# A change to a kernel

A Trainium2 kernel in raw Bass. Each change is traced through the code before it is run; then its result is given, and at the end why.

## The inputs

From the reference program:

~~~python
kernel_name = 'mk_adj_resnorm_d2_adj_r2_d7da6c'
~~~

The reference program's inputs, by name, type and shape:

~~~text
x: float32 [128, 64, 384]
adj: float32 [128, 64, 64]
L0_gnn_wq: float32 [384, 384]
L0_gnn_bq: float32 [384]
L0_gnn_wk: float32 [384, 384]
L0_gnn_bk: float32 [384]
L0_gnn_wv: float32 [384, 384]
L0_gnn_bv: float32 [384]
L0_gnn_wo: float32 [384, 384]
L0_gnn_bo: float32 [384]
L0_gnn_w1: float32 [384, 1536]
L0_gnn_b1: float32 [1536]
L0_gnn_w2: float32 [1536, 384]
L0_gnn_b2: float32 [384]
L0_gnn_alpha1: float32 [384]
L0_gnn_gamma1: float32 [384]
L0_gnn_alpha2: float32 [384]
L0_gnn_gamma2: float32 [384]
L1_gnn_Wq: float32 [384, 384]
L1_gnn_Wk: float32 [384, 384]
L1_gnn_Wv: float32 [384, 384]
L1_gnn_bv: float32 [384]
L1_gnn_Wo: float32 [384, 384]
L1_gnn_bo: float32 [384]
~~~

## The kernel

This version passes the check below. Parts that the changes do not touch are left out, as marked.

~~~python
from contextlib import ExitStack
import concourse.bass as bass
from concourse import mybir
F32 = mybir.dt.float32
F32R = mybir.dt.float32r
ALU = mybir.AluOpType
ACT = mybir.ActivationFunctionType
AX_X = mybir.AxisListType.X
P = 128
GRAPHS, NODES, D = 128, 64, 384
TOKENS = GRAPHS * NODES
TILES = 2
GROUP = TILES * P
GB = GROUP // NODES
NG = TOKENS // GROUP
KT = D // P
H0, H1 = 8, 12
DH0, DH1 = D // H0, D // H1
F = 1536
FC = F // P
FP = FC // 2
RING = 3
# ... lines 23 to 25 left out
N_TURNED = TILES * P // 32
# ... lines 27 to 35 left out
BLOCKS1, SPAN1 = head_blocks(H1)
NB0, NB1 = len(BLOCKS0), len(BLOCKS1)
# ... lines 38 to 44 stand in the diff
    with ExitStack() as ctx:
        def sb(name, shape, dt=F32):
            return ctx.enter_context(nc.sbuf_tensor(name, shape, dt))
        bank = [ctx.enter_context(nc.psum_tensor(f"a_bank{i}", [P, 512], F32)) for i in range(8)]
# ... lines 49 to 52 left out
        W = {n: [sb(f"a_{n}_{s}", [P, tall[n], wide[n]], F32R) for s in ("hi", "lo")] for n in ("w1", "w2")}
# ... lines 54 to 56 left out
        rows = {n: sb(f"a_{n}", [P, D]) for n in ("bo", "alpha1", "gamma1", "b2", "alpha2", "gamma2")}
        bv = sb("a_bv", [P, D])
        mask = sb("a_mask", [P, NB0])
# ... lines 60 to 66 stand in the diff
                 ("z", TILES * D), ("blocks", TILES * D)]
# ... lines 68 to 74 stand in the diff
        q = v["q"].rearrange("p (k n) -> p k n", k=KT)
# ... lines 76 to 79 left out
        prob = v["p"].rearrange("p (t c) -> p t c", t=TILES)
# ... lines 81 to 89 stand in the diff
        ssq1, ssq2, ssq3 = (sb(f"a_ssq{i}", [P, TILES]) for i in (1, 2, 3))
# ... lines 91 to 97 stand in the diff
            sem(n) for n in ("p_stored", "pt_loaded", "ctx_stored", "ctxt_loaded", "x1_stored", "x1t_loaded"))
        v_swapped = [sem(f"v_swapped{t}") for t in range(TILES)]
        pairs_zeroed, ones_set = sem("pairs_zeroed"), sem("ones_set")
        qk_mm, v_mm, s_mm, pv_mm, o_mm, f1_mm, f2_mm = (
            sem(n) for n in ("qk_mm", "v_mm", "s_mm", "pv_mm", "o_mm", "f1_mm", "f2_mm"))
        w_hi, xt_hi, q_done, x1t_hi, silu_done, hid_hi, exp_done, pt_done, ctxt_hi, sq1_done, sq2_done, sq3_done = (
            sem(n) for n in ("w_hi", "xt_hi", "q_done", "x1t_hi", "silu_done", "hid_hi", "exp_done",
                             "pt_done", "ctxt_hi", "sq1_done", "sq2_done", "sq3_done"))
        w_lo, kbias_set, xt_lo, k_done, x1t_lo, v_done, hid_lo, biased, maxed, shifted, rden_done, ctx_done = (
            sem(n) for n in ("w_lo", "kbias_set", "xt_lo", "k_done", "x1t_lo", "v_done", "hid_lo", "biased", "maxed",
                             "shifted", "rden_done", "ctx_done"))
        ctxt_lo, y1_done, x1_scaled, x1_done, y2_done, z_scaled, z_done, mean_done, x2_done, res_done = (
            sem(n) for n in ("ctxt_lo", "y1_done", "x1_scaled", "x1_done", "y2_done", "z_scaled", "z_done",
                             "mean_done", "x2_done", "res_done"))
# ... lines 112 to 116 left out
        ms1_done, ms2_done, ms3_done = (sem(f"ms{i}_done") for i in (1, 2, 3))
        SLOT = KT * D
# ... lines 119 to 122 left out
        next_pieces = [(n, next_w[m], attn_W[n], 0, KT, start["k_blocks"] + i * SLOT)
# ... lines 124 to 130 stand in the diff
        w1_hi, w1_lo, w2_hi, w2_lo = (sem(n) for n in ("w1_hi", "w1_lo", "w2_hi", "w2_lo"))
        next_loaded = [sem(f"next_loaded{i}") for i in range(4)]
        next_hi, next_lo = sem("next_hi"), sem("next_lo")
# ... lines 134 to 144 left out
        def halves(piece, s):
# ... lines 146 to 153 stand in the diff
                wait(sp, xt_lo, g)
                sp.dma_start(xt_raw.rearrange("p (k n) -> p k n", k=KT), xT[g]).then_inc(xt_loaded, 16)
            def load_adj(g):
                wait(sp, biased, TILES * g)
                sp.dma_start(adj_in[:], adj[g]).then_inc(adj_loaded, 16)
            def load_x(g):
                wait(sp, y1_done, TILES * g)
                sp.dma_start(x_bo, x[g]).then_inc(x_loaded, 16)
# ... lines 162 to 169 left out
            def store_p(g, t):
                sp.wait_ge(p_turned, TILES * g + t + 1)
                for s in range(P // 32):
                    sp.dma_start(scratch["p"][s, t], prob[32 * s:32 * s + 32, t, :].rearrange("p (u c) -> p u c", u=4)).then_inc(
                        p_stored, 16)
# ... lines 175 to 184 left out
            def load_ctxt(g):
                sp.wait_ge(ctx_stored, 16 * N_TURNED * (g + 1))
                sp.dma_start(turned_raw, scratch["ctxt"]).then_inc(ctxt_loaded, 16)
            def store_x1(g, t):
                sp.wait_ge(x1_turned, TILES * g + t + 1)
# ... lines 190 to 196 stand in the diff
            def store_x2t(g):
                for t in range(TILES):
                    sp.wait_ge(z_turned, TILES * g + t + 1)
                    store_blocks(z_blocks, x2T[g], t, x2t_stored)
# ... lines 201 to 213 stand in the diff
                rows_of = w["w1"].rearrange("(m k i) c -> m i k c", k=KT, i=32)
                for m in range(4):
                    sp.dma_start(w1_slots[i % len(w1_slots)][32 * m:32 * m + 32],
                                 rows_of[m][:, :, 512 * i:512 * i + 512]).then_inc(w1_loaded[i % len(w1_slots)], 16)
            def load_w2(which):
                for i in which:
                    if i >= len(w2_slots):
                        sp.wait_ge(w2_lo, i - len(w2_slots) + 1)
                    sp.dma_start(w2_slots[i % len(w2_slots)], w["w2"][i * P:(i + 1) * P, :]).then_inc(
                        w2_loaded[i % len(w2_slots)], 16)
# ... lines 224 to 230 left out
            for dst, name in ((bq, "bq"), (bk, "bk"), (mask, "mask0")):
                sp.dma_start(dst[:], w[name]).then_inc(early_loaded, 16)
            load_piece(sp, pieces[WV], w_loaded[WV], by_block=False)
            load_row(bv, "bv", early_loaded)
            load_row(rows["bo"], "bo", early_loaded)
            load_adj(0)
            load_xt(1)
# ... lines 238 to 248 stand in the diff
                    sp.wait_ge(ones_set, 1)
# ... lines 250 to 255 left out
                if nxt:
# ... lines 257 to 276 stand in the diff
                if late:
# ... lines 278 to 290 stand in the diff
            step(2, late=False)
# ... lines 292 to 302 left out
        def _(pe):
# ... lines 304 to 308 left out
            def qk(g):
                pe.wait_ge(xt_lo, g + 1)
# ... lines 311 to 317 stand in the diff
                    for s, (n, m) in enumerate(QK[u]):
                        for k in range(KT):
                            r = mm3(A[u][:, s * GROUP:(s + 1) * GROUP],
                                    [W[n][j][:, k, m * P:(m + 1) * P] for j in range(2)],
                                    [xt[j][:, k, :] for j in range(2)], k == 0, k == KT - 1)
                    r.then_inc(qk_mm, 1)
            def values(g, t):
                if isinstance(g, int) and g == 0:
# ... lines 326 to 331 stand in the diff
                    r = mm3(V_BANK[t][:, 0:D], [xt[j][:, k, t * P:(t + 1) * P] for j in range(2)],
                            [W["wv"][j][:, k, :] for j in range(2)], k == 0, k == KT - 1)
                r.then_inc(v_mm, 1)
            def pv(g, t, new):
                pe.wait_ge(pt_done, TILES * g + t + 1)
                pe.wait_ge(v_swapped[t], 32 * (g + 1))
                pe.wait_ge(v_kept, TILES * g + t + 1)
                if t == 0:
# ... lines 340 to 345 stand in the diff
                    for s in range(2):
# ... lines 347 to 367 left out
            def attn_out(g, t, new):
                if isinstance(g, int) and g == 0:
                    pe.wait_ge(w_lo, WO + 1)
# ... lines 371 to 376 stand in the diff
                    r = mm3(OUT_BANK[t][:, 0:D], [ctx_t[j][:, k, t * P:(t + 1) * P] for j in range(2)],
                            [W["wo"][j][:, k, :] for j in range(2)], k == 0, k == KT - 1)
                r.then_inc(o_mm, 1)
            def ffn1(f, p, new):
                if p == 0:
                    if isinstance(f, int) and f == 0:
# ... lines 383 to 389 stand in the diff
                    m = 2 * p + s
                    for k in range(KT):
                        r = mm3(A[p % 3][:, s * GROUP:(s + 1) * GROUP],
# ... lines 393 to 408 left out
            def step(g, new=True, nxt=True, back=True, ffn=True):
# ... lines 410 to 412 left out
                        pv(b, t, new)
# ... lines 414 to 439 stand in the diff
            for t in range(TILES):
                values(0, t)
# ... lines 442 to 451 left out
        def _(act):
# ... lines 453 to 455 left out
            def w1_high(i):
                act.wait_ge(w1_loaded[i % len(w1_slots)], 64 * (i // len(w1_slots) + 1))
                act.activation(W["w1"][0][:, :, 512 * i:512 * i + 512], w1_slots[i % len(w1_slots)], ACT.Copy).then_inc(w1_hi, 1)
            def w2_high(which):
                for i in which:
                    act.wait_ge(w2_loaded[i % len(w2_slots)], 16 * (i // len(w2_slots) + 1))
                    act.activation(W["w2"][0][:, i, :], w2_slots[i % len(w2_slots)], ACT.Copy).then_inc(w2_hi, 1)
            def split_x(g):
                act.wait_ge(xt_loaded, 16 * (g + 1))
                wait(act, v_mm, TILES * g)
                act.activation(xt[0][:].rearrange("p k n -> p (k n)"), xt_raw, ACT.Copy).then_inc(xt_hi, 1)
            def take_q(g, u):
# ... lines 468 to 485 left out
            def exp(g, t):
# ... lines 487 to 489 left out
                dst = pt[:, t, :].rearrange("p (r q h j) -> p r h q j", r=2, q=2, j=32)
# ... lines 491 to 493 left out
            def take_pt(g, t):
# ... lines 495 to 499 left out
                r.then_inc(pt_done, 1)
            def ctxt_high(g):
                act.wait_ge(ctxt_loaded, 16 * (g + 1))
                wait(act, o_mm, TILES * g)
                act.activation(ctx_t[0][:].rearrange("p k (n j) -> p k n j", j=32),
                               turned_raw.rearrange("p (n k j) -> p k n j", k=KT, j=32), ACT.Copy).then_inc(ctxt_hi, 1)
            def x1t_high(g):
# ... lines 507 to 513 stand in the diff
                    act.wait_ge(w2_lo, FC)
# ... lines 515 to 537 left out
            act.wait_ge(early_loaded, 16 * N_EARLY)
            act.wait_ge(kbias_set, 1)
# ... lines 540 to 555 stand in the diff
                        exp(g, t)
                if first:
# ... lines 558 to 584 stand in the diff
                    high(next_pieces[2], next_loaded[2], 64, next_hi)
                    high(next_pieces[3], next_loaded[3], 16, next_hi)
# ... lines 587 to 605 stand in the diff
            step(3)
            with act.Fori(4, NG - 1) as g:
                step(g)
            step(NG - 1, nxt=False)
# ... lines 610 to 613 left out
        def _(dve):
            def low(piece, hi, count, done):
                dve.wait_ge(hi, count)
                dve.tensor_tensor(halves(piece, 1), stage(piece),
                                  halves(piece, 0).bitcast(F32), ALU.subtract).then_inc(done, 1)
            def w2_low(which):
                for i in which:
                    dve.wait_ge(w2_hi, i + 1)
                    dve.tensor_tensor(W["w2"][1][:, i, :], w2_slots[i % len(w2_slots)], W["w2"][0][:, i, :].bitcast(F32),
                                      ALU.subtract).then_inc(w2_lo, 1)
            def split_x(g):
                dve.wait_ge(xt_hi, g + 1)
                dve.tensor_tensor(xt[1][:].rearrange("p k n -> p (k n)"), xt_raw,
                                  xt[0][:].bitcast(F32).rearrange("p k n -> p (k n)"), ALU.subtract).then_inc(xt_lo, 1)
            def take_k(g):
                dve.wait_ge(qk_mm, 3 * g + 1)
                wait(dve, s_mm, TILES * g)
                for k in (1, 2):
                    for b in range(*SPAN0[k][:2]):
                        r = dve.tensor_scalar(k_blocks[:, :, b, :],
# ... lines 634 to 643 stand in the diff
                dve.wait_ge(v_mm, TILES * g + t + 1)
                wait(dve, v_swapped[t], 32 * g)
                wait(dve, v_kept, TILES * (g - 1) + t + 1)
                dve.tensor_tensor(v_by_head[:, t, :, :, 0:DH0],
                                  V_BANK[t][:, 0:D].rearrange("p (h r d) -> p h r d", r=2, d=DH0),
                                  bv[:].rearrange("p (h r d) -> p h r d", r=2, d=DH0), ALU.add).then_inc(v_done, 1)
            def hidden_low(f, p):
                dve.wait_ge(hid_hi, FP * f + p + 1)
                dve.tensor_tensor(hid[1][:, p % RING, :], silu[:, p % 2, :], hid[0][:, p % RING, :].bitcast(F32),
                                  ALU.subtract).then_inc(hid_lo, 1)
            def soften(g, t):
# ... lines 655 to 666 left out
                dve.tensor_tensor(s, s, smax[:, t, :].unsqueeze(2).broadcast_to([P, H0, NODES]),
                                  ALU.subtract).then_inc(shifted, 1)
            def turn_p(g, t):
                dve.wait_ge(exp_done, TILES * g + t + 1)
                dve.transpose(prob[:, t, :], pt[:, t, :]).then_inc(p_turned, 1)
            def take_ctx(g, t):
                o = PV_BANK[t][:, 0:2 * VE].rearrange("p (h c) -> p h c", c=VW)
                dve.wait_ge(pv_mm, TILES * g + t + 1)
# ... lines 675 to 681 stand in the diff
                dve.wait_ge(ctx_done, TILES * g + t + 1)
                if t == 0:
                    wait(dve, x1_stored, 16 * N_TURNED * g)
                dve.transpose(blocks[:, t, :], ctxt[:, t, :]).then_inc(ctx_turned, 1)
            def take_y1(g, t):
                dve.wait_ge(o_mm, TILES * g + t + 1)
                if t == 0:
                    dve.wait_ge(xbo_done, g + 1)
                wait(dve, x1b2_done, TILES * (g - 1) + t + 1)
                dve.tensor_tensor(x1[:, t, :], OUT_BANK[t][:, 0:D], x_bo[:, t, :], ALU.add).then_inc(y1_done, 1)
# ... lines 692 to 698 left out
                    dve.tensor_tensor(x1[:, t, :], x1[:, t, :], rows["gamma1"][:], ALU.add).then_inc(x1_done, 1)
# ... lines 700 to 704 left out
            def take_y2(f, t):
                dve.wait_ge(f2_mm, FP * (f + 1))
                dve.wait_ge(x1b2_done, TILES * f + t + 1)
                if t == 0:
                    wait(dve, x2_stored, 16 * f)
                dve.tensor_tensor(z[:, t, :], ACC[t][:, 0:D], x1_b2[:, t, :], ALU.add).then_inc(y2_done, 1)
# ... lines 711 to 723 left out
            def layer_norm(e, stored):
# ... lines 725 to 736 left out
                    dve.tensor_tensor(z[:, t, :], z[:, t, :], shared["bo"][:], ALU.add).then_inc(res_done, 1)
# ... lines 738 to 749 left out
            take_k(0)
# ... lines 751 to 759 stand in the diff
                    for t in range(TILES):
                        turn_ctx(b, t)
# ... lines 762 to 793 stand in the diff
                    for t in range(TILES):
# ... lines 795 to 824 stand in the diff
            step(3)
            with dve.Fori(4, NG - 1) as g:
                step(g)
            step(NG - 1, nxt=False)
# ... lines 829 to 832 left out
        def _(pool):
# ... lines 834 to 859 left out
            def add_b2(g):
                for t in range(TILES):
                    pool.wait_ge(x1_done, TILES * g + t + 1)
                    wait(pool, y2_done, TILES * (g - 1) + t + 1)
                    pool.tensor_tensor(x1_b2[:, t, :], x1[:, t, :], rows["b2"][:], ALU.add).then_inc(x1b2_done, 1)
# ... lines 865 to 868 left out
            for i in range(N_W1):
                w1_low(i)
# ... lines 871 to 876 stand in the diff
                    bias_x(b)
                if late:
                    root3(e)
                if back:
                    if not ffn:
                        pool.wait_ge(const_loaded, 16 * N_CONST)
# ... lines 883 to 903 left out
def layer1(nc, block, sem, x2, x2T, adj, out, shared, last, free):
# ... lines 905 to 907 left out
    with ExitStack() as ctx:
        def sb(name, shape, dt=F32):
            return ctx.enter_context(nc.sbuf_tensor(name, shape, dt))
        one = [ctx.enter_context(nc.psum_tensor(f"b_bank{i}", [P, 512], F32)) for i in range(4)]
        two = [ctx.enter_context(nc.psum_tensor(f"b_banks{i}", [P, 1024], F32)) for i in range(2)]
        QK_BANK = (1, 0, 2)
        V_BANK, PV_BANK, TURN_BANK = (3, 1), (2, 0), (3, 2)
# ... lines 915 to 927 stand in the diff
        ctxt = sb("b_ctx", [P, TILES, D])
        unused = sb("b_unused", [P, TILES, D])
        ctx_t = [sb(f"b_ctxt_{s}", [P, TILES, D], F32R) for s in ("hi", "lo")]
        smax, samax, rden = (sb(f"b_{n}", [P, TILES, H1]) for n in ("smax", "samax", "rden"))
# ... lines 932 to 946 stand in the diff
            sem("b_" + n) for n in ("v_kept", "shifted", "var_done", "rstd_done", "shift_done"))
        @block.sync
        def _(sp):
            def load_xt(g):
                wait(sp, xt_lo, g)
                sp.dma_start(xt_raw, x2T[g]).then_inc(xt_loaded, 16)
# ... lines 953 to 962 left out
            def store(g):
                sp.wait_ge(out_done, TILES * (g + 1))
                sp.dma_start(out[g], normed[:]).then_inc(out_stored, 16)
# ... lines 966 to 972 stand in the diff
                    load_xt(g + 1)
# ... lines 974 to 998 left out
        def _(pe):
# ... lines 1000 to 1003 left out
            def qk(g, u):
# ... lines 1005 to 1019 left out
            def values(g, t):
# ... lines 1021 to 1116 left out
        def _(act):
            def xt_high(g):
                act.wait_ge(xt_loaded, 16 * (g + 1))
                wait(act, v_mm, TILES * g)
                act.activation(xt[0][:].rearrange("p k (n j) -> p k n j", j=32),
                               xt_raw.rearrange("p (n k j) -> p k n j", k=KT, j=32), ACT.Copy).then_inc(xt_hi, 1)
            def take_q(g, u):
# ... lines 1124 to 1147 left out
            def ctxt_high(g, t):
                act.wait_ge(ct_mm, TILES * g + t + 1)
                wait(act, o_mm, TILES * (g - 1) + t + 1)
                act.activation(ctx_t[0][:, t, :], one[TURN_BANK[t]][:, 0:D], ACT.Copy).then_inc(ctxt_hi, 1)
# ... lines 1152 to 1155 left out
            def norm(g):
                act.wait_ge(shift_done, g + 1)
                wait(act, out_stored, 16 * g)
# ... lines 1159 to 1165 stand in the diff
            last["scalar"][1]()
# ... lines 1167 to 1201 left out
        def _(dve):
            def xt_low(g):
                dve.wait_ge(xt_hi, g + 1)
                dve.tensor_tensor(xt[1][:].rearrange("p k (n j) -> p k n j", j=32),
                                  xt_raw.rearrange("p (n k j) -> p k n j", k=KT, j=32),
                                  xt[0][:].bitcast(F32).rearrange("p k (n j) -> p k n j", j=32),
                                  ALU.subtract).then_inc(xt_lo, 1)
            def take_k(g):
# ... lines 1210 to 1219 left out
            def take_v(g, t):
# ... lines 1221 to 1257 left out
            def finish(g):
                dve.wait_ge(res_loaded, 16 * (g + 1))
                wait(dve, out_done, TILES * g)
                for t in range(TILES):
                    dve.wait_ge(o_mm, TILES * g + t + 1)
                    dve.scalar_tensor_tensor(out=y[:, t, :], in0=two[t][:, 0:D], scalar=1.0, in1=res[:, t, :],
                                             op0=ALU.mult, op1=ALU.add, accum_out=ysum[:, t:t + 1]).then_inc(y_done, 1)
# ... lines 1265 to 1271 stand in the diff
                r = dve.memset(v_by_head[:, t, :, :, DH1:VW], 1.0)
            r.then_inc(ones_set, 1)
            take_k(0)
# ... lines 1275 to 1335 left out
def program(nc, a, out):
    x2 = nc.dram_tensor("x2", (TOKENS, D), F32).ap()
    x2T = nc.dram_tensor("x2T", (NG, P, TILES * D), F32).ap()
    p_turned = nc.dram_tensor("p_turned", (P, TILES * H0 * NODES), F32).ap()
# ... lines 1340 to 1345 left out
    xT = a["xT"].rearrange("(k p) (g n) -> g p k n", p=P, n=GROUP)
    scratch = {"pt": p_turned, "p": p_turned.rearrange("(u i) (t s c) -> s t i u c", i=32, t=TILES, s=P // 32),
# ... lines 1348 to 1353 left out
    with ExitStack() as ctx:
        def sb(name, shape, dt=F32):
            return ctx.enter_context(nc.sbuf_tensor(name, shape, dt))
        def sem(name):
            return ctx.enter_context(nc.semaphore(name))
        shared = {"W": {n: [sb(f"{n}_{s}", [P, KT, D], F32R) for s in ("hi", "lo")]
                        for n in ("wq", "wk", "wv", "wo")},
# ... lines 1361 to 1369 stand in the diff
    import concourse.bacc as bacc
    from concourse.bass_utils import run_bass_kernel_spmd
    def block_mask(heads, blocks):
        rows = np.arange(P)[:, None]
# ... lines 1374 to 1383 left out
        elif name in ("L0_gnn_bq", "L0_gnn_bk", "L0_gnn_b1"):
# ... lines 1385 to 1399 left out
~~~

## The check

Each version is built for the chip and then run in the instruction-level simulator with its race detector on. The run must end, and the outputs must be finite and agree with the reference within bounds. A version can fail by a data race, a semaphore race, a deadlock, NaN or inf, wrong values, a read of memory that it has not written, or a refusal by the build. The simulator fills memory that was never written with NaN and refuses most reads of bytes that still belong to an earlier tile.

## Change 1, to the kernel above

~~~diff
--- before.py
+++ after.py
@@ -38,7 +38,7 @@
 def wait(eng, sem, value):
     if not isinstance(value, int) or value > 0:
         eng.wait_ge(sem, value)
-def layer0(nc, block, sem, x, xT, adj, w, next_w, x2, x2T, scratch, shared):
+def layer0(nc, block, sem, x, xT, adj, w, next_w, x2, x2T, next_x, scratch, shared):
     VW = DH0 + 1
     VE = H0 // 2 * VW
     S = H0 * NODES
@@ -60,7 +60,7 @@
         kbias = sb("a_kbias", [P, NB0])
         bq, bk, b1 = sb("a_bq", [P, KT]), sb("a_bk", [P, KT]), sb("a_b1", [P, FC])
         half, eps_rms, eps_ln = (shared[n] for n in ("half", "eps_rms", "eps_ln"))
-        sizes = [("xt_raw", KT * GROUP), ("x_bo", TILES * D), ("x_res", TILES * D),
+        sizes = [("x_bo", TILES * D), ("x_res", TILES * D),
                  ("q", KT * GROUP), ("k_blocks", GB * NB0 * NODES), ("v_nat", TILES * 2 * VE),
                  ("v_pairs", GB * 2 * VE), ("p", TILES * S), ("pt", TILES * S),
                  ("ctx", TILES * D), ("x1", TILES * D), ("x1_b2", TILES * D), ("silu", 2 * 512),
@@ -68,7 +68,7 @@
         work = sb("a_work", [P, sum(n for _, n in sizes)])
         start = {name: sum(n for _, n in sizes[:i]) for i, (name, _) in enumerate(sizes)}
         v = {name: work[:, start[name]:start[name] + n] for name, n in sizes}
-        xt_raw, turned_raw = v["xt_raw"], v["ctx"]
+        xt_raw, turned_raw = shared["xt_raw"][:], v["ctx"]
         x_bo, x_res, ctxt, x1, x1_b2, z, blocks = (
             v[n].rearrange("p (t d) -> p t d", t=TILES) for n in ("x_bo", "x_res", "ctx", "x1", "x1_b2", "z", "blocks"))
         z_blocks = v["p"][:, 0:TILES * D].rearrange("p (t d) -> p t d", t=TILES)
@@ -81,9 +81,11 @@
         pt = v["pt"].rearrange("p (t c) -> p t c", t=TILES)
         silu = v["silu"].rearrange("p (s c) -> p s c", s=2)
         adj_in = sb("a_adj", [P, TILES, NODES])
-        xt = [sb(f"a_xt_{s}", [P, KT, GROUP], F32R) for s in ("hi", "lo")]
+        xt = shared["xt"]
         ctx_t = [sb(f"a_ctxt_{s}", [P, KT, GROUP], F32R) for s in ("hi", "lo")]
         x1_t = [sb(f"a_x1t_{s}", [P, KT, GROUP], F32R) for s in ("hi", "lo")]
+        with ExitStack() as before:
+            hid_stage = [before.enter_context(nc.sbuf_tensor(f"a_hid_stage{i}", [P, RING, 512], F32)) for i in range(2)]
         hid = [sb(f"a_hid_{s}", [P, RING, 512], F32R) for s in ("hi", "lo")]
         smax = sb("a_smax", [P, TILES, H0])
         rden = sb("a_rden", [P, TILES, H0])
@@ -91,7 +93,7 @@
         ms1, ms2, ms3 = (sb(f"a_ms{i}", [P, TILES]) for i in (1, 2, 3))
         rstd1, rstd2, rstd3 = (sb(f"a_rstd{i}", [P, TILES]) for i in (1, 2, 3))
         zsum, nmean, nmean_c = (sb(f"a_{n}", [P, TILES]) for n in ("zsum", "nmean", "nmean_c"))
-        early_loaded, const_loaded = sem("early_loaded"), sem("const_loaded")
+        early_loaded, const_loaded, late_loaded = sem("early_loaded"), sem("const_loaded"), sem("late_loaded")
         xt_loaded, x_loaded, res_loaded, adj_loaded, x2_stored, x2t_stored = (
             sem(n) for n in ("xt_loaded", "x_loaded", "res_loaded", "adj_loaded", "x2_stored", "x2t_stored"))
         p_stored, pt_loaded, ctx_stored, ctxt_loaded, x1_stored, x1t_loaded = (
@@ -124,7 +126,9 @@
                        for i, (n, m) in enumerate(zip(("wq", "wk", "wv", "wo"), ("Wq", "Wk", "Wv", "Wo")))]
         N_W1 = F // 512
         w1_slots = [work[:, start[n]:start[n] + KT * 512].rearrange("p (k c) -> p k c", k=KT) for n in ("x1", "x_bo")]
+        w1_slots.append(hid_stage[0][:])
         w2_slots = [work[:, start["silu"] + i * D:start["silu"] + (i + 1) * D] for i in range(2)]
+        w2_slots += [hid_stage[1][:].rearrange("p r c -> p (r c)")[:, i * D:(i + 1) * D] for i in range(4)]
         w_loaded = [sem(f"w_loaded{i}") for i in range(len(pieces))]
         w1_loaded = [sem(f"w1_loaded{i}") for i in range(len(w1_slots))]
         w2_loaded = [sem(f"w2_loaded{i}") for i in range(len(w2_slots))]
@@ -146,8 +150,10 @@
             _, _, dst, t, k, _ = piece
             return dst[s][:, t:t + k, :]
         N_EARLY = 3 + 2
-        N_CONST = len(rows) - 1 + 3 + 2
+        N_CONST, N_LATE = 4, 6
         last = {}
+        def x1t_raw(g):
+            return v["z"] if isinstance(g, int) and g == 0 else turned_raw
         @block.sync
         def _(sp):
             def load_xt(g):
@@ -190,7 +196,7 @@
                 store_blocks(blocks, scratch["x1"], t, x1_stored)
             def load_x1t(g):
                 sp.wait_ge(x1_stored, 16 * N_TURNED * (g + 1))
-                sp.dma_start(turned_raw, scratch["x1t"]).then_inc(x1t_loaded, 16)
+                sp.dma_start(x1t_raw(g), scratch["x1t"]).then_inc(x1t_loaded, 16)
             def store_x2(g):
                 sp.wait_ge(res_done, TILES * (g + 1))
                 sp.dma_start(x2[g], z).then_inc(x2_stored, 16)
@@ -201,13 +207,16 @@
             def load_row(dst, name, loaded):
                 sp.dma_start(dst[:], w[name].rearrange("(a d) -> a d", a=1).broadcast_to([P, D])).then_inc(loaded, 16)
             def load_consts():
-                for name in rows:
-                    if name != "bo":
-                        load_row(rows[name], name, const_loaded)
-                for dst, name in ((shared["mask"], "mask1"), (b1, "b1"), (shared["ident"], "ident")):
-                    sp.dma_start(dst[:], w[name]).then_inc(const_loaded, 16)
-                load_row(shared["bo"], "bo1", const_loaded)
-                load_row(shared["bv"], "bv1", const_loaded)
+                for name in ("alpha1", "gamma1", "b2"):
+                    load_row(rows[name], name, const_loaded)
+                sp.dma_start(b1[:], w["b1"]).then_inc(const_loaded, 16)
+            def load_late():
+                for name in ("alpha2", "gamma2"):
+                    load_row(rows[name], name, late_loaded)
+                for name in ("bo", "bv"):
+                    load_row(shared[name], name + "1", late_loaded)
+                for dst, name in ((shared["mask"], "mask1"), (shared["ident"], "ident")):
+                    sp.dma_start(dst[:], w[name]).then_inc(late_loaded, 16)
             def load_w1(i):
                 if i >= len(w1_slots):
                     sp.wait_ge(w1_lo, i - len(w1_slots) + 1)
@@ -238,11 +247,14 @@
             load_piece(sp, pieces[WO], w_loaded[WO], by_block=True)
             for i in range(2):
                 load_w1(i)
-            load_w2(range(0, 2))
+            def load_next_x():
+                sp.wait_ge(xt_lo, NG)
+                sp.wait_ge(x2t_stored, 16 * N_TURNED)
+                sp.dma_start(xt_raw, next_x).then_inc(shared["next_xt_loaded"], 16)
             def step(g, new=True, nxt=True, back=True, ffn=True, late=True):
                 b, f, e = g - 1, g - 2, g - 3
-                first = new and not back
-                if nxt and not first:
+                first, second = new and not back, back and not ffn
+                if nxt and ffn and late:
                     load_xt(g + 1)
                 if first:
                     sp.wait_ge(pairs_zeroed, 1)
@@ -257,20 +269,23 @@
                     load_adj(g + 1)
                 if back:
                     load_ctxt(b)
-                if new:
-                    for t in range(TILES):
-                        store_p(g, t)
-                if first:
-                    load_w1(2)
+                if second:
                     load_consts()
                 if new:
+                    for t in range(TILES):
+                        store_p(g, t)
                     load_pt(g)
                 if first:
-                    sp.wait_ge(w1_lo, N_W1)
-                if new and (nxt or back):
+                    load_xt(2)
+                    load_w1(2)
+                    sp.wait_ge(w1_lo, 2)
+                    load_x(0)
+                    load_w2(range(0, 6))
+                elif second:
+                    load_xt(3)
+                    load_x(1)
+                elif new:
                     load_x(g)
-                if first:
-                    load_w2(range(2, 10))
                 if back:
                     for t in range(TILES):
                         store_x1(b, t)
@@ -278,13 +293,15 @@
                     store_x2(e)
                 if back:
                     load_x1t(b)
-                if back and not ffn:
-                    load_w2(range(10, FC))
+                if second:
+                    load_w2(range(6, FC))
+                    load_late()
                 if late:
                     store_x2t(e)
                 if ffn:
                     load_res(f)
                 if ffn and not new and back:
+                    load_next_x()
                     load_next()
             step(0, back=False, ffn=False, late=False)
             step(1, ffn=False, late=False)
@@ -311,7 +328,7 @@
                 for u in range(3):
                     if isinstance(g, int) and g == 0:
                         pe.wait_ge(w_lo, WK + 1 if u == 0 else WQ + 1)
-                    elif isinstance(g, int) and g < 3:
+                    elif isinstance(g, int) and g < 4:
                         pe.wait_ge(*((k_done, g) if u == 0 else (q_done, 2 * (g - 1) + u)))
                     else:
                         pe.wait_ge(silu_done, FP * (g - 3) + 4 + u)
@@ -326,6 +343,8 @@
                     pe.wait_ge(w_lo, WV + 1)
                 elif isinstance(g, int) and g == 1:
                     pe.wait_ge(*((v_done, 1) if t == 0 else (biased, 1)))
+                elif isinstance(g, int) and g < 4:
+                    pe.wait_ge(*((ctx_done, TILES * (g - 1)) if t == 0 else (biased, TILES * (g - 1) + 1)))
                 else:
                     pe.wait_ge(y1_done, TILES * (g - 2) + t + 1)
                 for k in range(KT):
@@ -340,6 +359,8 @@
                     pe.wait_ge(biased, TILES * (g + 1))
                 elif new:
                     pe.wait_ge(v_done, TILES * (g + 1) + 1)
+                    if isinstance(g, int) and g < 3:
+                        wait(pe, y1_done, TILES * g)
                 else:
                     pe.wait_ge(y1_done, TILES * g)
                 for h in range(H0 // 2):
@@ -371,6 +392,8 @@
                 if t == 0:
                     pe.wait_ge(ctxt_lo, g + 1)
                     pe.wait_ge(ctx_done, TILES * (g + 1))
+                    if isinstance(g, int) and g < 2:
+                        pe.wait_ge(v_done, TILES * (g + 3))
                 elif new:
                     pe.wait_ge(biased, TILES * (g + 1) + 1)
                 for k in range(KT):
@@ -383,7 +406,8 @@
                         pe.wait_ge(w1_lo, N_W1)
                     pe.wait_ge(x1t_lo, f + 1)
                 if p < 3 and new:
-                    pe.wait_ge(*((k_done, f + 3) if p == 0 else (q_done, 2 * (f + 2) + p)))
+                    n = 1 if isinstance(f, int) and f == 0 else 0
+                    pe.wait_ge(*((k_done, f + 3 + n) if p == 0 else (q_done, 2 * (f + 2 + n) + p)))
                 else:
                     pe.wait_ge(silu_done, FP * f + p - 2)
                 for s in range(2):
@@ -414,26 +438,28 @@
                 if new:
                     for t in range(TILES):
                         scores(g, t, back)
-                if nxt and not ffn:
+                ahead = nxt and isinstance(g, int) and g < 3
+                if ahead:
                     qk(g + 1)
+                    for t in range(TILES):
+                        values(g + 1, t)
                 if ffn:
                     for p in range(3):
                         ffn1(f, p, new)
                     ffn2(f, 0)
                     ffn1(f, 3, new)
                     ffn2(f, 1)
-                    ffn1(f, 4, new)
                 if back:
                     for t in range(TILES):
                         attn_out(b, t, new)
                 if ffn:
+                    ffn1(f, 4, new)
                     ffn2(f, 2)
                     ffn1(f, 5, new)
                     for p in range(3, FP):
                         ffn2(f, p)
-                if nxt:
-                    if ffn:
-                        qk(g + 1)
+                if nxt and not ahead:
+                    qk(g + 1)
                     for t in range(TILES):
                         values(g + 1, t)
             qk(0)
@@ -507,7 +533,7 @@
                 act.wait_ge(x1t_loaded, 16 * (g + 1))
                 wait(act, f1_mm, FP * g)
                 act.activation(x1_t[0][:].rearrange("p k (n j) -> p k n j", j=32),
-                               turned_raw.rearrange("p (n k j) -> p k n j", k=KT, j=32), ACT.Copy).then_inc(x1t_hi, 1)
+                               x1t_raw(g).rearrange("p (n k j) -> p k n j", k=KT, j=32), ACT.Copy).then_inc(x1t_hi, 1)
             def hidden(f, p):
                 act.wait_ge(f1_mm, FP * f + p + 1)
                 if isinstance(f, int) and f == 0 and p == 0:
@@ -540,16 +566,24 @@
             for u in (1, 2):
                 take_q(0, u)
             split_x(1)
+            def next_x():
+                act.wait_ge(shared["next_xt_loaded"], 16)
+                act.wait_ge(v_mm, TILES * NG)
+                act.activation(xt[0][:].rearrange("p k (n j) -> p k n j", j=32),
+                               xt_raw.rearrange("p (n k j) -> p k n j", k=KT, j=32), ACT.Copy).then_inc(shared["next_xt_hi"], 1)
             def step(g, new=True, nxt=True, back=True, ffn=True, late=True):
                 b, f, e = g - 1, g - 2, g - 3
                 first, second = new and not back, back and not ffn
+                ahead = nxt and isinstance(g, int) and g < 3
                 if first:
                     act.wait_ge(pairs_zeroed, 1)
                     act.wait_ge(ones_set, 1)
+                if ahead and not first:
+                    split_x(g + 1)
                 if new:
                     for t in range(TILES):
                         keep_v(g, t)
-                if ffn:
+                if ffn and not ahead:
                     hidden(f, 0)
                 if new:
                     for t in range(TILES):
@@ -558,27 +592,37 @@
                     high(pieces[WO], w_loaded[WO], 64, w_hi)
                     for i in range(2):
                         w1_high(i)
+                if second:
+                    w2_high(range(0, 6))
+                if ahead:
+                    for u in (1, 2):
+                        take_q(g + 1, u)
+                if ffn and ahead:
+                    x1t_high(f)
+                    hidden(f, 0)
                 if ffn:
                     hidden(f, 1)
-                if nxt and not first:
+                if nxt and not ahead:
                     split_x(g + 1)
+                if back:
+                    ctxt_high(b)
                 if ffn:
                     hidden(f, 2)
                     hidden(f, 3)
-                if back:
-                    ctxt_high(b)
                 if not new and ffn and not back:
                     for i in range(2):
                         high(next_pieces[i], next_loaded[i], 64, next_hi)
                 if late:
                     variance(e)
-                if ffn:
+                if second:
+                    act.wait_ge(const_loaded, 16 * N_CONST)
+                if ffn and not back:
                     hidden(f, 4)
                 if back:
-                    if second:
-                        act.wait_ge(const_loaded, 16 * N_CONST)
                     for t in range(TILES):
                         square(x1, y1_done, ssq1, sq1_done, TILES * b + t + 1, t, ctxt[:, t, :])
+                    if ffn:
+                        hidden(f, 4)
                 if ffn:
                     hidden(f, 5)
                 if not new and ffn and not back:
@@ -587,19 +631,19 @@
                 if new:
                     for t in range(TILES):
                         take_pt(g, t)
+                if first:
+                    w1_high(2)
+                if second:
+                    w2_high(range(6, FC))
                 if back and not second:
                     x1t_high(b)
-                if nxt:
+                if nxt and not ahead:
                     for u in (1, 2):
                         take_q(g + 1, u)
-                if first:
-                    w1_high(2)
-                    w2_high(range(0, 8))
-                if second:
-                    w2_high(range(8, FC))
-                    x1t_high(b)
                 if ffn and (new or back):
                     mean_square(f)
+                if ffn and back and not new:
+                    next_x()
             step(0, back=False, ffn=False, late=False)
             step(1, ffn=False, late=False)
             step(2, late=False)
@@ -634,10 +678,10 @@
                                               A[0][:, (k - 1) * GROUP:k * GROUP].rearrange("p (g n) -> p g n", g=GB),
                                               bk[:, k:k + 1], mask[:, b:b + 1], ALU.add, ALU.mult)
                 r.then_inc(k_done, 1)
-            def turned_low(dst, hi, done, n):
+            def turned_low(dst, raw, hi, done, n):
                 dve.wait_ge(hi, n)
                 dve.tensor_tensor(dst[1][:].rearrange("p k (n j) -> p k n j", j=32),
-                                  turned_raw.rearrange("p (n k j) -> p k n j", k=KT, j=32),
+                                  raw.rearrange("p (n k j) -> p k n j", k=KT, j=32),
                                   dst[0][:].bitcast(F32).rearrange("p k (n j) -> p k n j", j=32),
                                   ALU.subtract).then_inc(done, 1)
             def take_v(g, t):
@@ -675,7 +719,8 @@
                 dve.reciprocal(rden[:, t, :], o[:, :, DH0]).then_inc(rden_done, 1)
                 dve.wait_ge(rden_done, TILES * g + t + 1)
                 if t == 0:
-                    wait(dve, x1t_lo, g)
+                    if not isinstance(g, int) or g > 1:
+                        dve.wait_ge(x1t_lo, g)
                 dve.tensor_tensor(ctxt[:, t, :].rearrange("p (h c) -> p h c", h=H0), o[:, :, 0:DH0],
                                   rden[:, t, :].unsqueeze(2).broadcast_to([P, H0, DH0]), ALU.mult).then_inc(ctx_done, 1)
             def turn_ctx(g, t):
@@ -751,9 +796,18 @@
             for t in range(TILES):
                 take_v(0, t)
             split_x(1)
+            def next_x():
+                dve.wait_ge(shared["next_xt_hi"], 1)
+                dve.tensor_tensor(xt[1][:].rearrange("p k (n j) -> p k n j", j=32),
+                                  xt_raw.rearrange("p (n k j) -> p k n j", k=KT, j=32),
+                                  xt[0][:].bitcast(F32).rearrange("p k (n j) -> p k n j", j=32),
+                                  ALU.subtract).then_inc(shared["next_xt_lo"], 1)
             def step(g, new=True, nxt=True, back=True, ffn=True, late=True):
                 b, f, e = g - 1, g - 2, g - 3
                 first, second = new and not back, back and not ffn
+                ahead = nxt and isinstance(g, int) and g < 3
+                if ahead and not first:
+                    split_x(g + 1)
                 if back:
                     for t in range(TILES):
                         take_ctx(b, t)
@@ -762,32 +816,43 @@
                 if new:
                     for t in range(TILES):
                         soften(g, t)
-                if ffn:
+                if ffn and not ahead:
                     hidden_low(f, 0)
                 if new:
                     for t in range(TILES):
                         turn_p(g, t)
+                if ahead:
+                    take_k(g + 1)
                 if first:
                     low(pieces[WO], w_hi, WO + 1, w_lo)
+                if ahead:
+                    for t in range(TILES):
+                        take_v(g + 1, t)
+                if second:
+                    w2_low(range(0, 6))
+                if ffn and ahead:
+                    turned_low(x1_t, x1t_raw(f), x1t_hi, x1t_lo, f + 1)
+                    hidden_low(f, 0)
                 if ffn:
                     hidden_low(f, 1)
-                if nxt and not first:
+                if nxt and not ahead:
                     split_x(g + 1)
+                if back:
+                    turned_low(ctx_t, turned_raw, ctxt_hi, ctxt_lo, b + 1)
                 if late:
                     rms_norm(e)
                 if ffn:
                     hidden_low(f, 2)
                     hidden_low(f, 3)
-                if back:
-                    turned_low(ctx_t, ctxt_hi, ctxt_lo, b + 1)
                 if not new and ffn and not back:
                     for i in range(2):
                         low(next_pieces[i], next_hi, i + 1, next_lo)
+                if back:
+                    for t in range(TILES):
+                        take_y1(b, t)
                 if ffn:
                     hidden_low(f, 4)
                 if back:
-                    for t in range(TILES):
-                        take_y1(b, t)
                     if second:
                         dve.wait_ge(const_loaded, 16 * N_CONST)
                     scale_x1(b)
@@ -795,30 +860,27 @@
                         turn_x1(b, t)
                 if ffn:
                     hidden_low(f, 5)
-                if late:
-                    layer_norm(e, g + 1 if new else NG)
-                if nxt:
-                    take_k(g + 1)
-                if ffn:
-                    for t in range(TILES):
-                        take_y2(f, t)
-                if back and not second:
-                    turned_low(x1_t, x1t_hi, x1t_lo, b + 1)
-                if first:
-                    for t in range(TILES):
-                        take_v(g + 1, t)
-                    w2_low(range(0, 8))
-                if second:
-                    for t in range(TILES):
-                        take_v(g + 1, t)
-                    w2_low(range(8, FC))
-                    turned_low(x1_t, x1t_hi, x1t_lo, b + 1)
-                elif nxt and not first:
-                    for t in range(TILES):
-                        take_v(g + 1, t)
                 if not new and ffn and not back:
                     for i in range(2, 4):
                         low(next_pieces[i], next_hi, i + 1, next_lo)
+                if isinstance(g, int) and g == 3:
+                    dve.wait_ge(late_loaded, 16 * N_LATE)
+                if late:
+                    layer_norm(e, g + 1 if new else NG)
+                if nxt and not ahead:
+                    take_k(g + 1)
+                if ffn:
+                    for t in range(TILES):
+                        take_y2(f, t)
+                if back and not second:
+                    turned_low(x1_t, x1t_raw(b), x1t_hi, x1t_lo, b + 1)
+                if second:
+                    w2_low(range(6, FC))
+                if nxt and not ahead:
+                    for t in range(TILES):
+                        take_v(g + 1, t)
+                if ffn and back and not new:
+                    next_x()
             step(0, back=False, ffn=False, late=False)
             step(1, ffn=False, late=False)
             step(2, late=False)
@@ -871,6 +933,8 @@
             pool.wait_ge(early_loaded, 16 * N_EARLY)
             def step(g, new=True, nxt=True, back=True, ffn=True, late=True):
                 b, f, e = g - 1, g - 2, g - 3
+                if isinstance(g, int) and g == 3:
+                    pool.wait_ge(late_loaded, 16 * N_LATE)
                 if late:
                     bias_res(e)
                 if back:
@@ -915,13 +979,12 @@
         W = {n: shared["W"][n.lower()] for n in ("Wq", "Wk", "Wv", "Wo")}
         ident, mask = shared["ident"], shared["mask"]
         half, eps_ln, bv = shared["half"], shared["eps_ln"], shared["bv"]
-        xt_raw, res, y, normed = (sb(f"b_{n}", [P, TILES, D]) for n in ("xt_raw", "res", "y", "normed"))
-        xt_raw = xt_raw[:].rearrange("p t d -> p (t d)")
+        res, y, normed = (sb(f"b_{n}", [P, TILES, D]) for n in ("res", "y", "normed"))
+        xt_raw, xt = shared["xt_raw"][:], shared["xt"]
         adj_in = sb("b_adj", [P, TILES, NODES])
         v_pairs = sb("b_v_pairs", [P, GB, 2 * VE])
         v_nat = sb("b_v_nat", [P, TILES, 2 * VE])
         v_by_head = v_nat[:].rearrange("p t (r h c) -> p t h r c", r=2, c=VW)
-        xt = [sb(f"b_xt_{s}", [P, KT, GROUP], F32R) for s in ("hi", "lo")]
         q = sb("b_q", [P, KT, GROUP])
         k_blocks = sb("b_k_blocks", [P, GB, NB1, NODES])
         score, prob, pt = (sb(f"b_{n}", [P, TILES, S]) for n in ("score", "p", "pt"))
@@ -932,15 +995,14 @@
         ysum, nmean, nmean_c, ssq = (sb(f"b_{n}", [P, TILES]) for n in ("ysum", "nmean", "nmean_c", "ssq"))
         var, rstd, ymean = (sb(f"b_{n}", [P, TILES]) for n in ("var", "rstd", "ymean"))
         pairs_zeroed, ones_set = sem("b_pairs_zeroed"), sem("b_ones_set")
-        xt_loaded, res_loaded, adj_loaded, out_stored = (sem("b_" + n) for n in (
-            "xt_loaded", "res_loaded", "adj_loaded", "out_stored"))
+        xt_loaded, xt_hi, xt_lo = (shared[n] for n in ("next_xt_loaded", "next_xt_hi", "next_xt_lo"))
+        res_loaded, adj_loaded, out_stored = (sem("b_" + n) for n in ("res_loaded", "adj_loaded", "out_stored"))
         v_swapped = [sem(f"b_v_swapped{t}") for t in range(TILES)]
         qk_mm, v_mm, s_mm, pt_mm, pv_mm, ct_mm, o_mm = (sem("b_" + n) for n in (
             "qk_mm", "v_mm", "s_mm", "pt_mm", "pv_mm", "ct_mm", "o_mm"))
-        xt_hi, q_done, exp_done, pt_done, ctxt_hi = (sem("b_" + n) for n in (
-            "xt_hi", "q_done", "exp_done", "pt_done", "ctxt_hi"))
-        xt_lo, k_done, v_done, biased, maxed, magnitude, rden_done, rden_masked, ctx_done, ctxt_lo = (
-            sem("b_" + n) for n in ("xt_lo", "k_done", "v_done", "biased", "maxed", "magnitude", "rden_done",
+        q_done, exp_done, pt_done, ctxt_hi = (sem("b_" + n) for n in ("q_done", "exp_done", "pt_done", "ctxt_hi"))
+        k_done, v_done, biased, maxed, magnitude, rden_done, rden_masked, ctx_done, ctxt_lo = (
+            sem("b_" + n) for n in ("k_done", "v_done", "biased", "maxed", "magnitude", "rden_done",
                                     "rden_masked", "ctx_done", "ctxt_lo"))
         y_done, mean_done, out_done, sq_done = (sem("b_" + n) for n in ("y_done", "mean_done", "out_done", "sq_done"))
         v_kept, shifted, var_done, rstd_done, shift_done = (
@@ -966,7 +1028,6 @@
             sp.wait_ge(*free["f1_mm"])
             sp.wait_ge(free["x2_stored"], 16 * (NG - 1))
             sp.wait_ge(free["x2t_stored"], 16 * N_TURNED * (NG - 1))
-            load_xt(0)
             load_adj(0)
             def step(g, front=True, back=True, late=True, more=True):
                 if front and more:
@@ -1159,7 +1220,6 @@
                 for t in range(TILES):
                     act.activation(normed[:, t, :], y[:, t, :], ACT.Identity, bias=ymean[:, t:t + 1],
                                    scale=rstd[:, t:t + 1]).then_inc(out_done, 1)
-            xt_high(0)
             last["scalar"][0]()
             for u in range(2):
                 take_q(0, u)
@@ -1265,7 +1325,6 @@
                 dve.wait_ge(y_done, TILES * (g + 1))
                 dve.tensor_scalar(nmean[:], ysum[:], -1.0 / D, None, ALU.mult).then_inc(mean_done, 1)
                 dve.tensor_scalar(nmean_c[:], ysum[:], -ROOT / D, None, ALU.mult).then_inc(mean_done, 1)
-            xt_low(0)
             last["vector"][0]()
             dve.memset(v_pairs[:], 0.0).then_inc(pairs_zeroed, 1)
             for t in range(TILES):
@@ -1361,9 +1420,11 @@
                   "ident": sb("ident", [P, P]), "mask": sb("mask_l1", [P, NB1]), "bo": sb("bo_l1", [P, D]),
                   "bv": sb("bv_l1", [P, D])}
         shared |= {n: sb(n, [P, TILES]) for n in ("half", "eps_rms", "eps_ln")}
+        shared |= {"xt": [sb(f"xt_{s}", [P, KT, GROUP], F32R) for s in ("hi", "lo")], "xt_raw": sb("xt_raw", [P, KT * GROUP])}
+        shared |= {n: sem(n) for n in ("next_xt_loaded", "next_xt_hi", "next_xt_lo")}
         block = ctx.enter_context(nc.Block())
         last, free = layer0(nc, block, sem, groups(a["x"]), xT, groups(a["adj"]), w0, w1, groups(x2),
-                            x2T.rearrange("g (m i) (s c) -> g s i m c", i=32, c=D // 4), scratch, shared)
+                            x2T.rearrange("g (m i) (s c) -> g s i m c", i=32, c=D // 4), x2T[0], scratch, shared)
         layer1(nc, block, sem, groups(x2), x2T, groups(a["adj"]), groups(out), shared, last, free)
 def kernel(**inputs):
     import numpy as np
~~~

### Trace

1. The hunks, in the diff's order:
- `layer0` gains `next_x`. `xt_raw` leaves `work`; `xt` and `xt_raw` become shared.
- `hid_stage` is allocated and released, then `hid` is allocated. There are now three w1 slots and six w2 slots.
- Constants split into `N_CONST` 4 and `N_LATE` 6. `x1t_raw(0)` is `z`.
- SP: loads reordered, `load_next_x` added.
- PE: qk and values move ahead for g<3, with new bank waits; `ffn1(f, 4)` follows `attn_out`.
- ACT and DVE: matching reorder, `next_x` added, `take_ctx(1)` loses a wait.
- Pool and DVE: `late_loaded` waits at g=3.
- Layer 1: takes the shared xt, its semaphores and the first split.

2. Staging. Each `hid_stage` is 3*512*4 = 6144 bytes, as is each `hid` half, so they cover the same bytes. w1 slot 2 is [P,3,512]; four w2 slots take 4*384 = 1536 floats, an exact fit. Can `hidden(0,0)` overwrite unread weights? It waits `w2_lo` 12, and its `f1_mm` wait follows PE's `w1_lo` 3. Both staging halves have been read by then. `load_w2(range(6, FC))` waits `w2_lo` 1 to 6, and `w2_high` waits 32 on each slot's second use. The silu slots hold 768 of 1024 floats. This closes.

3. `load_x(0)` lands on w1 slot 1. SP first waits `w1_lo` 2, so both halves of chunk 1 have been taken. w1 chunk 2 no longer reuses slot 0.

4. xt loads. Group 1 is in the prologue, 2 in step 0 (`xt_lo` 2), 3 in step 1 (`xt_lo` 3). Step 2 has no load because `late` is false, and step 3 loads 4. ACT's `split_x(2)` waits `xt_loaded` 48 and `v_mm` 4, which `values(1)` of step 0 supplies. No group is missed or doubled.

5. PSUM A banks. `qk(3)` in step 2 waits `k_done` 3 and `q_done` 5 and 6. `ffn1(0,0..2)` then waits `k_done` 4 and `q_done` 7 and 8, the readers of `qk(3)`. Question: in step 3 `ffn1(1,0..2)` waits again for `k_done` 4 and `q_done` 7 and 8, already old, while the last writers were `ffn1(0,3..5)`. What holds it back? PE ran `ffn2(0,3..5)` first, whose operands are `hid` halves made after silu read those banks. The `ffn2` wait line is left out, but the step from `hid_hi` to `hid_lo` is printed. `qk(4)` waits `silu_done` 10, 11, 12, which is right.

6. The remaining banks. Their map is left out; the waits imply X = V0, PV1, OUT0; Y = V1, S0, OUT1; Z = S1, PV0. Step 1: `pv(0,1)` on X waits `v_done` 3; `values(2,0)` waits `ctx_done` 2; `values(2,1)` waits `biased` 3; `attn_out(0,0)` waits `v_done` 6. Step 2: `pv(1,1)` waits `v_done` 5 and `y1_done` 2, which also frees Y for `scores(2,0)`. `values(3)` waits `ctx_done` 4 and `biased` 5; `attn_out(1)` waits `v_done` 8. Step 3: `pv(2,1)` waits `v_done` 7 and `y1_done` 4; `values(4,0)` waits `y1_done` 5. The loop keeps the older waits.

7. Deadlock in step 1? SP blocks in `load_x(1)` on `y1_done` 2. That needs `attn_out(0)`, thus `v_done` 6 and `ctxt_lo` 1. DVE runs `take_v(2)`, `w2_low(0..5)`, ctx low, then `take_y1`. w2 chunks 0 to 5 were issued in step 0, and `load_ctxt(0)` and `load_consts` precede the block on SP. ACT's `w2_high(6..11)` comes after `take_pt(1)`, whose load was already issued. The chain ends.

8. A middle trip: PE runs `ffn1` 0 to 2, `ffn2` 0, `ffn1` 3, `ffn2` 1, `attn_out`, `ffn1` 4. ACT has `ctxt_high` before `hidden` 2 and the squares before `hidden` 4. DVE has `take_y1` before `hidden_low` 4. No engine waits for something queued behind its own wait.

9. `take_ctx(1)` skips `x1t_lo`. Who else touches the ctx bytes? `load_x1t(0)` now writes `z`, 768 floats, the right size. The squares' scratch output on ctxt is followed by `scale_x1(0)`, whose scale is made from those sums and which DVE runs in step 1. DVE also waited for `ctxt_hi`. `take_ctx(2)` keeps `x1t_lo` 2. `z` is read by `x1t_high(0)` and its low half before `take_y2(0)` overwrites it on DVE. Closed.

10. The hand-over. `load_next_x` waits `xt_lo` NG = 32 and `x2t_stored` 128. Could later stores fill that 128? The Trainium skill's DMA page warns that shared counts can be met by other transfers. Here SP has already issued the store of group 29, after `z_turned` from a DVE stream that reuses `z_blocks`; the reuse wait is in left-out lines. ACT waits `v_mm` 64 before overwriting `xt`. Layer 1 starts with its count at 1, as `load_xt(1)` requires.

11. Constants. The const list is alpha1, gamma1, b2, b1: four, 64 in all. The late list is alpha2, gamma2, bo, bv, mask, ident: six, 96. Pool waits 96 before `bias_res(0)`. DVE waits just before `layer_norm(0)`, whose printed line reads `shared["bo"]`. Question: does `rms_norm(0)`, ahead of that wait in step 3, read `alpha2`? Its body is left out. If it first waits for Pool's biased residual, Pool's wait covers it; if it scales before such a wait, that wait does not cover the read. Printed lines do not settle this.

12. Printed accesses all find an ordering line. The riskiest visible one is `ffn1(1,0)` onto A[0], closed through `hid_lo` by the earlier `ffn2`. The open doubt is alpha2 in `rms_norm(0)`, which would be a data race. The forecast is a pass, with that reservation.

Verdict before the run: it passes the check (chance of passing: 60 in 100).

### Result

The version passed the check. It also gave the right result on a Trainium2 chip.

## Why change 1 passed

A near version deadlocked:

~~~text
DeadlockException: Deadlock detected!
simulate(): machine quiescent with 36 timeline(s) still parked — deadlock:
  core 0 I-191: parked on SemWait { wait: SyncWait { sync_type: semaphore, id: 164, ant_name: Some("ctx_turned"), wait_mode: sem_ge_imm, wait_value: Some(3), wait_reg: None }, receive_overhead_ns: 0 }
  core 0 I-2766: parked on SemWait { wait: SyncWait { sync_type: semaphore, id: 150, ant_name: Some("shifted"), wait_mode: sem_ge_imm, wait_value: Some(5), wait_reg: None }, receive_overhead_ns: 4 }
[cut]
~~~

From that version to this one (the hunks that bear on the fault; 2 others are left out):

~~~diff
--- before.py
+++ after.py
@@ -153,4 +153,6 @@
         N_CONST, N_LATE = 4, 6
         last = {}
+        def x1t_raw(g):
+            return v["z"] if isinstance(g, int) and g == 0 else turned_raw
         @block.sync
         def _(sp):
@@ -195,5 +197,5 @@
             def load_x1t(g):
                 sp.wait_ge(x1_stored, 16 * N_TURNED * (g + 1))
-                sp.dma_start(turned_raw, scratch["x1t"]).then_inc(x1t_loaded, 16)
+                sp.dma_start(x1t_raw(g), scratch["x1t"]).then_inc(x1t_loaded, 16)
             def store_x2(g):
                 sp.wait_ge(res_done, TILES * (g + 1))
@@ -532,5 +534,5 @@
                 wait(act, f1_mm, FP * g)
                 act.activation(x1_t[0][:].rearrange("p k (n j) -> p k n j", j=32),
-                               turned_raw.rearrange("p (n k j) -> p k n j", k=KT, j=32), ACT.Copy).then_inc(x1t_hi, 1)
+                               x1t_raw(g).rearrange("p (n k j) -> p k n j", k=KT, j=32), ACT.Copy).then_inc(x1t_hi, 1)
             def hidden(f, p):
                 act.wait_ge(f1_mm, FP * f + p + 1)
@@ -677,8 +679,8 @@
                                               bk[:, k:k + 1], mask[:, b:b + 1], ALU.add, ALU.mult)
                 r.then_inc(k_done, 1)
-            def turned_low(dst, hi, done, n):
+            def turned_low(dst, raw, hi, done, n):
                 dve.wait_ge(hi, n)
                 dve.tensor_tensor(dst[1][:].rearrange("p k (n j) -> p k n j", j=32),
-                                  turned_raw.rearrange("p (n k j) -> p k n j", k=KT, j=32),
+                                  raw.rearrange("p (n k j) -> p k n j", k=KT, j=32),
                                   dst[0][:].bitcast(F32).rearrange("p k (n j) -> p k n j", j=32),
                                   ALU.subtract).then_inc(done, 1)
@@ -718,5 +720,6 @@
                 dve.wait_ge(rden_done, TILES * g + t + 1)
                 if t == 0:
-                    wait(dve, x1t_lo, g)
+                    if not isinstance(g, int) or g > 1:
+                        dve.wait_ge(x1t_lo, g)
                 dve.tensor_tensor(ctxt[:, t, :].rearrange("p (h c) -> p h c", h=H0), o[:, :, 0:DH0],
                                   rden[:, t, :].unsqueeze(2).broadcast_to([P, H0, DH0]), ALU.mult).then_inc(ctx_done, 1)
@@ -829,5 +832,5 @@
                     w2_low(range(0, 6))
                 if ffn and ahead:
-                    turned_low(x1_t, x1t_hi, x1t_lo, f + 1)
+                    turned_low(x1_t, x1t_raw(f), x1t_hi, x1t_lo, f + 1)
                     hidden_low(f, 0)
                 if ffn:
~~~

The easiest place to break is the DVE stream of step 2. The change moves `turned_low(x1_t, ...)` for group 0 out of step 1 and into step 2, behind `take_ctx(1, 0)`. With `wait(dve, x1t_lo, g)`, `take_ctx(1, 0)` would wait for `x1t_lo` 1, which only that later DVE instruction raises. The engine would wait on its own queue. The rule comes from the code: a wait cannot be met by an increment behind it in the same stream.

The message fits. `ctx_turned` 3 is `turn_ctx(1, 0)` (2*1+0+1), and `shifted` 5 is `soften(2, 0)` (2*2+0+1). Both stand behind the blocked `take_ctx(1, 0)`. The parked instructions are likely the SP store of ctx and ACT's `exp(2, 0)`. The DVE wait itself is not among the printed entries.

`if not isinstance(g, int) or g > 1:` drops that wait. It is safe because `x1t_raw(0)` is `v["z"]`: the load and both halves of group 0 no longer use the ctx bytes that `take_ctx(1, 0)` rewrites. `take_y2(0, t)`, which rewrites `z`, follows the low half in DVE's step 2. `take_ctx(2, 0)` may keep `x1t_lo` 2, because group 1's low half ends step 2. Dropping the wait without moving the buffer: not run.

The trace in hindsight. Step 9 decided it: it found the dropped `x1t_lo` wait, the move to `z` and the order before `take_y2(0)`. It treated the wait only as a data guard and did not see that keeping it would deadlock step 2. Step 7 tested only step 1 for deadlock and step 8 only a middle trip.

Step 6 guessed the bank map. Steps 5 and 10 leaned on left-out waits, and step 11 on the left-out body of `rms_norm`. The pass shows no reported race on `alpha2` in the simulator, so that doubt is settled for the check.

To carry over. When a producer is moved to a later step of an unrolled pipeline, compare its place in its engine's stream with every wait on its semaphore in that same stream. If such a wait is dropped, check that the buffer it guarded has moved and that the new buffer is read before its next writer.
